# A change to a kernel

A Trainium2 kernel in Tile. Each change is traced through the code before it is run; then its result is given, and at the end why.

## The inputs

From the reference program:

~~~python
kernel_name = 'mk_seq_preln_d1_jaxref_r4_1d669d'
~~~

The reference program's inputs, by name, type and shape:

~~~text
L0_attn_x: float32 [8, 1024, 256]
L0_attn_ln_g: float32 [256]
L0_attn_ln_b: float32 [256]
L0_attn_W_in: float32 [256, 1024]
L0_attn_conv_w: float32 [512, 1, 4]
L0_attn_conv_b: float32 [512]
L0_attn_W_xproj: float32 [512, 96]
L0_attn_W_dt: float32 [64, 512]
L0_attn_b_dt: float32 [512]
L0_attn_A_log: float32 [512, 16]
L0_attn_D_param: float32 [512]
L0_attn_W_out: float32 [512, 256]
L0_ffn_Wg: float32 [256, 8]
L0_ffn_bg: float32 [8]
L0_ffn_W1: float32 [8, 256, 512]
L0_ffn_b1: float32 [8, 512]
L0_ffn_W2: float32 [8, 512, 256]
L0_ffn_b2: float32 [8, 256]
L0_ffn_gamma: float32 [256]
L0_ffn_beta: float32 [256]
~~~

## The kernel

This version passes the check below. Lines that stand in the diff are not repeated here, as marked.

~~~python
from contextlib import ExitStack
import concourse.bass as bass
import concourse.tile as tile
from concourse import mybir
# ... lines 5 to 10 stand in the diff
ALU = mybir.AluOpType
AX = mybir.AxisListType
PSUM = bass.MemoryType.PSUM
DRAM = bass.MemoryType.DRAM
B, L, DM = 8, 1024, 256
NTOK = B * L
DI = 512
NS = 16
DTR = 64
NE = 8
FF = 512
TC = 256
NCH = L // TC
NTT = NTOK // 128
EPS = 1e-5
MT = 256
NMT = (2 * NTOK + NE * (MT - 1)) // MT
RW = 260
WROW = 2308
NROW = NMT * MT
@with_exitstack
def tile_mamba_moe(
    ctx: ExitStack,
    tc: tile.TileContext,
    x, ln_g, ln_b, W_in, conv_w, conv_b, W_xproj, W_dt, b_dt, A_log, D_param, W_out,
    Wg, bg, b2, gamma, beta, wpack,
    c_ident, c_mask, c_su, c_dest, c_k33, c_desc, c_pcol, c_eidx,
    out,
):
    nc = tc.nc
    ve, se, ge, pe = nc.vector, nc.scalar, nc.gpsimd, nc.tensor
    dram = ctx.enter_context(tc.tile_pool(name="dram", bufs=1, space=DRAM))
    x1_d = dram.tile([NTOK, DM], F32, name="x1_d")
    xb_d = dram.tile([NTOK, DM], F32, name="xb_d")
    c_d = dram.tile([NS, NTOK], F32, name="c_d")
    xs_d = dram.tile([NROW, RW], F32, name="xs_d")
    o_d = dram.tile([2 * NTOK, DM], F32, name="o_d")
    keep = ctx.enter_context(tc.tile_pool(name="keep", bufs=1))
    ident = keep.tile([128, 128], F32, name="ident")
    nc.sync.dma_start(ident, c_ident)
    su = keep.tile([128, 128], F32, name="su")
    nc.sync.dma_start(su, c_su)
    ones = keep.tile([128, 128], F32, name="ones")
    ge.memset(ones, 1.0)
    mhalf = keep.tile([128, 16], F32, name="mhalf")
    ge.memset(mhalf, -0.5)
    rc = keep.tile([128, NE], F32, name="rc")
    ve.memset(rc, 0.0)
    desc = keep.tile([128, NE], F32, name="desc")
    nc.sync.dma_start(desc, c_desc)
    dest = keep.tile([128, 2, NTT], I32, name="dest")
    nc.sync.dma_start(dest, c_dest)
    eidx = keep.tile([128, NE], F32, name="eidx")
    nc.sync.dma_start(eidx, c_eidx)
    pcol = keep.tile([128, 1], F32, name="pcol")
    nc.sync.dma_start(pcol, c_pcol)
    k33 = keep.tile([128, 33], F32, name="k33")
    nc.sync.dma_start(k33, c_k33)
    alloc = keep.tile([128, NE], F32, name="alloc")
    ve.memset(alloc, 0.0)
    p0 = keep.tile([128, NE], F32, name="p0")
    ve.memset(p0, 0.0)
    tot = keep.tile([128, 1], F32, name="tot")
    ve.memset(tot, 0.0)
    pex = keep.tile([128, 1], F32, name="pex")
    ve.memset(pex, 0.0)
    def rstd(dst, var, tmp, n):
        ve.tensor_scalar(tmp, var, EPS, None, ALU.add)
# ... lines 79 to 99 stand in the diff
            ve.tensor_tensor(wil, wi, wih.bitcast(F32), ALU.subtract)
            wd = ld.tile([128, DI], F32, name="wd")
            nc.sync.dma_start(wd[0:64], W_dt)
# ... lines 103 to 108 stand in the diff
        nc.sync.dma_start(wo, W_out.rearrange("(k p) f -> p k f", p=128))
        wg = cst.tile([128, 2, NE], F32, name="wg")
        nc.sync.dma_start(wg, Wg.rearrange("(k p) f -> p k f", p=128))
        bgs = cst.tile([128, NE], F32, name="bgs")
        nc.sync.dma_start(bgs, bg.partition_broadcast(128))
        cw = cst.tile([128, 4, 4], F32, name="cw")
        nc.sync.dma_start(cw, conv_w.rearrange("(k p) o f -> p k (o f)", p=128))
        cb = cst.tile([128, 4], F32, name="cb")
        nc.sync.dma_start(cb, conv_b.rearrange("(k p) -> p k", p=128))
        bdt = cst.tile([128, 4], F32, name="bdt")
        nc.sync.dma_start(bdt, b_dt.rearrange("(k p) -> p k", p=128))
        dp = cst.tile([128, 4], F32, name="dp")
        nc.sync.dma_start(dp, D_param.rearrange("(k p) -> p k", p=128))
        lg = cst.tile([128, 2], F32, name="lg")
        nc.sync.dma_start(lg, ln_g.rearrange("(k p) -> p k", p=128))
        lb = cst.tile([128, 2], F32, name="lb")
# ... lines 125 to 134 stand in the diff
        nc.sync.dma_start(
            xs_d.rearrange("(r p) c -> p r c", p=128),
            patt.unsqueeze(1).broadcast_to([128, NROW // 128, RW]),
# ... lines 138 to 187 stand in the diff
                    ch = (pr * 2 + j) * 128
                    n = 0
                    for k in range(2):
# ... lines 191 to 301 stand in the diff
            f = F.pop(c)
            g = sb1.tile([128, 4, TC], F32, name="g")
            for d in range(4):
                ve.scalar_tensor_tensor(g[:, d, :], f["u"][:, d, :], dp[:, d : d + 1], f["ys"][d // 2][:, d % 2, :], ALU.mult, ALU.add)
            ve.tensor_tensor(g, g, f["sz"], ALU.mult)
            yield
            po = psm.tile([128, 2, DM], F32, name="pm")
# ... lines 309 to 314 stand in the diff
            bn = sb2.tile([128, 2, 6], F32, name="bn2")
# ... lines 316 to 324 stand in the diff
            nc.sync.dma_start(xb_d[T0 : T0 + TC, :].rearrange("(i p) d -> p i d", p=128), xb)
            yield
            tp = psm.tile([128, 2, TC], F32, name="pm")
# ... lines 328 to 333 stand in the diff
            pl = psm.tile([128, 2, NE], F32, name="pm")
# ... lines 335 to 340 stand in the diff
            yield
            if q == NCH - 1:
                yield from route(b)
        def route(b):
            lgt = LG.pop(b)
            S8 = [128, 8, NE]
            O = sb1.tile([128, 2, 8, NE], F32, name="O")
            lw = sb1.tile(S8, F32, name="lw")
            t8 = sb1.tile(S8, F32, name="t8")
            mx = sb1.tile([128, 4, 8], F32, name="mx")
            db = desc.unsqueeze(1).broadcast_to(S8)
            cur = lgt
            for k in range(2):
                ve.tensor_reduce(mx[:, k, :], cur, AX.X, ALU.max)
                ve.tensor_tensor(t8, cur, mx[:, k, :].unsqueeze(2).broadcast_to(S8), ALU.is_equal)
                ve.tensor_tensor(t8, t8, db, ALU.mult)
                ve.tensor_reduce(mx[:, 2, :], t8, AX.X, ALU.max)
                ve.tensor_tensor(O[:, k], t8, mx[:, 2, :].unsqueeze(2).broadcast_to(S8), ALU.is_equal)
                if k == 0:
                    ve.tensor_scalar(t8, O[:, 0], -1.0, 1.0, ALU.mult, ALU.add)
                    ve.tensor_tensor(lw, lgt, t8, ALU.mult)
                    ve.scalar_tensor_tensor(lw, O[:, 0], -3.0e38, lw, ALU.mult, ALU.add)
                    cur = lw
            gt = sb1.tile([128, 3, 8], F32, name="gt")
            ve.tensor_tensor(gt[:, 2, :], mx[:, 1, :], mx[:, 0, :], ALU.subtract)
            se.activation(gt[:, 2, :], gt[:, 2, :], AF.Exp)
            ve.tensor_scalar(gt[:, 1, :], gt[:, 2, :], 1.0, None, ALU.add)
            ve.reciprocal(gt[:, 0, :], gt[:, 1, :])
            ve.tensor_tensor(gt[:, 1, :], gt[:, 0, :], gt[:, 2, :], ALU.mult)
            yield
            ve.tensor_tensor(t8, O[:, 0], O[:, 1], ALU.add)
            pp = psm.tile([128, 2, 8, NE], F32, name="pm")
            t8f = t8.rearrange("p i e -> p (i e)")
            pe.matmul(pp[:, 0].rearrange("p i e -> p (i e)"), su, t8f, start=True, stop=True)
            pe.matmul(pp[:, 1].rearrange("p i e -> p (i e)"), ones, t8f, start=True, stop=True)
            cs = sb1.tile([128, NE, 8], F32, name="cs")
            for e in range(NE):
                ve.tensor_tensor_scan(cs[:, e, :], ones[:, 0:8], pp[:, 1, :, e], rc[:, e : e + 1], ALU.mult, ALU.add)
            csv = cs.rearrange("p e i -> p i e")
            ve.tensor_tensor(lw, csv, pp[:, 1], ALU.subtract)
            ve.tensor_tensor(lw, lw, pp[:, 0], ALU.add)
            ve.tensor_copy(rc, cs[:, :, 7])
            yield
            pk = sb1.tile([128, NE, 33], F32, name="pk")
            v = sb1.tile([128, 8, NE], F32, name="v")
            S33 = [128, NE, 33]
            ve.tensor_tensor(pk, rc.unsqueeze(2).broadcast_to(S33), k33.unsqueeze(1).broadcast_to(S33), ALU.is_gt)
            ve.tensor_reduce(v[:, 0, :], pk, AX.X, ALU.add)
            ve.tensor_tensor(v[:, 1, :], v[:, 0, :], alloc, ALU.subtract)
            ve.tensor_tensor_scan(v[:, 2, :], ones[:, 0:NE], v[:, 1, :], tot, ALU.mult, ALU.add)
            ve.tensor_tensor(v[:, 3, :], v[:, 2, :], v[:, 1, :], ALU.subtract)
            ve.tensor_tensor(v[:, 4, :], v[:, 3, :], alloc, ALU.subtract)
            ve.tensor_scalar(v[:, 4, :], v[:, 4, :], float(MT), None, ALU.mult)
            ve.tensor_scalar(v[:, 5, :], alloc, float(MT), None, ALU.mult)
            ve.tensor_tensor(v[:, 6, :], v[:, 4, :], p0, ALU.subtract)
            O2 = sb1.tile(S8, F32, name="O2")
            ve.tensor_tensor(O2, lw, v[:, 5, :].unsqueeze(1).broadcast_to(S8), ALU.is_ge)
            ve.tensor_tensor(O2, O2, v[:, 6, :].unsqueeze(1).broadcast_to(S8), ALU.mult)
            ve.tensor_tensor(O2, O2, p0.unsqueeze(1).broadcast_to(S8), ALU.add)
            ve.tensor_tensor(lw, lw, O2, ALU.add)
            ve.tensor_scalar(v[:, 7, :], v[:, 1, :], 0.0, None, ALU.is_gt)
            ve.tensor_tensor(v[:, 7, :], v[:, 7, :], v[:, 6, :], ALU.mult)
            ve.tensor_tensor(p0, p0, v[:, 7, :], ALU.add)
            ve.tensor_copy(alloc, v[:, 0, :])
            ve.tensor_copy(tot, v[:, 2, NE - 1 : NE])
            ve.tensor_scalar(v[:, 5, :], v[:, 3, :], pcol, None, ALU.is_le)
            ve.tensor_scalar(v[:, 6, :], v[:, 2, :], pcol, None, ALU.is_gt)
            ve.tensor_tensor(v[:, 5, :], v[:, 5, :], v[:, 6, :], ALU.mult)
            ve.tensor_tensor(v[:, 5, :], v[:, 5, :], eidx, ALU.mult)
            ve.tensor_reduce(v[:, 6, 0:1], v[:, 5, :], AX.X, ALU.add)
            ve.tensor_tensor(pex, pex, v[:, 6, 0:1], ALU.add)
            pos = sb1.tile([128, 2, 8], F32, name="pos")
            for k in range(2):
                ve.tensor_tensor(t8, O[:, k], lw, ALU.mult)
                ve.tensor_reduce(pos[:, k, :], t8, AX.X, ALU.add)
            posi = sb2.tile([128, 2, 8], I32, name="posi")
            ve.tensor_copy(posi, pos)
            yield
            for i in range(8):
                row = sb2.tile([128, 2, RW], F32, name="row")
                r0 = b * L + i * 128
                for k in range(2):
                    nc.sync.dma_start(row[:, k, 0:DM], xb_d[r0 : r0 + 128, :])
                ve.memset(row[:, :, 258:260], 0.0)
                ve.tensor_copy(row[:, :, 256:257].bitcast(I32), dest[:, :, b * 8 + i : b * 8 + i + 1])
                ve.tensor_copy(row[:, :, 257:258], gt[:, 0:2, i : i + 1])
                for k in range(2):
                    ge.indirect_dma_start(
                        xs_d, bass.IndirectOffsetOnAxis(ap=posi[:, k, i : i + 1].bitcast(U32), axis=0),
                        row[:, k, :], None,
                    )
# ... lines 432 to 460 stand in the diff
        m3 = p2.enter_context(tc.tile_pool(name="m3", bufs=3))
        q1 = p2.enter_context(tc.tile_pool(name="q1", bufs=2, space=PSUM))
        gam = m1.tile([128, DM], F32, name="gam")
        nc.sync.dma_start(gam, gamma.partition_broadcast(128))
        bet = m1.tile([128, DM], F32, name="bet")
        nc.sync.dma_start(bet, beta.partition_broadcast(128))
        dg = m1.tile([128, 128], F32, name="dg")
        ve.tensor_scalar(dg, ident, pex, None, ALU.mult)
        pw = q1.tile([128, 128], F32, name="pt")
        pe.matmul(pw, ones, dg, start=True, stop=True)
        wf = m1.tile([128, 128], F32, name="wf")
        ve.tensor_scalar(wf, pw, 128.0, pcol, ALU.mult, ALU.add)
        widx = m1.tile([128, 128], I32, name="widx")
        ve.tensor_copy(widx, wf)
        for j in range(NMT):
            wpk = m2.tile([128, WROW], F32, name="wpk")
            ge.indirect_dma_start(wpk, None, wpack, bass.IndirectOffsetOnAxis(ap=widx[:, j : j + 1].bitcast(U32), axis=0))
            xs2 = m3.tile([128, 2, RW], F32, name="xs2")
            nc.sync.dma_start(xs2, xs_d[j * MT : (j + 1) * MT, :].rearrange("(h p) c -> p h c", p=128))
            whi = m2.tile([128, 2048], F32R, name="whi")
            wlo = m2.tile([128, 2048], F32R, name="wlo")
            se.copy(whi, wpk[:, 0:2048])
            ve.tensor_tensor(wlo, wpk[:, 0:2048], whi.bitcast(F32), ALU.subtract)
            pt = q1.tile([128, 2, MT], F32, name="pt")
            for h in range(2):
                for k in range(2):
                    pe.transpose(pt[:, k, h * 128 : (h + 1) * 128], xs2[:, h, k * 128 : (k + 1) * 128], ident)
            xh = m2.tile([128, 2, MT], F32R, name="xh")
            xl = m2.tile([128, 2, MT], F32R, name="xl")
            se.copy(xh, pt)
            ve.tensor_tensor(xl, pt, xh.bitcast(F32), ALU.subtract)
            hf = m2.tile([128, 4, MT], F32, name="hf")
            for f2 in range(2):
                ph = q1.tile([128, 2, MT], F32, name="ph")
                for jj in range(2):
                    fo = (f2 * 2 + jj) * 128
                    n = 0
                    for k in range(2):
                        for w_, x_ in ((wlo, xh), (whi, xl), (whi, xh)):
                            pe.matmul(ph[:, jj, :], w_[:, k * 512 + fo : k * 512 + fo + 128], x_[:, k, :], start=(n == 0), stop=(n == 5))
                            n += 1
                    se.activation(hf[:, f2 * 2 + jj, :], ph[:, jj, :], AF.Relu, bias=wpk[:, 2048 + f2 * 2 + jj : 2049 + f2 * 2 + jj])
            hhi = m2.tile([128, 4, MT], F32R, name="hhi")
            hlo = m2.tile([128, 4, MT], F32R, name="hlo")
            ve.tensor_copy(hhi, hf)
            ve.tensor_tensor(hlo, hf, hhi.bitcast(F32), ALU.subtract)
            po = q1.tile([128, 2, DM], F32, name="po")
            ob = m3.tile([128, 2, DM], F32, name="ob")
            for h in range(2):
                n = 0
                for k in range(4):
                    for h_, w_ in ((hlo, whi), (hhi, wlo), (hhi, whi)):
                        pe.matmul(po[:, h, :], h_[:, k, h * 128 : (h + 1) * 128], w_[:, 1024 + k * 256 : 1280 + k * 256], start=(n == 0), stop=(n == 11))
                        n += 1
                ve.tensor_tensor(ob[:, h, :], po[:, h, :], wpk[:, 2052:2308], ALU.add)
                ge.tensor_scalar(ob[:, h, :], ob[:, h, :], xs2[:, h, 257:258], None, ALU.mult)
                ge.indirect_dma_start(
                    o_d, bass.IndirectOffsetOnAxis(ap=xs2[:, h, 256:257].bitcast(U32), axis=0),
                    ob[:, h, :], None, bounds_check=2 * NTOK - 1, oob_is_err=False,
                )
        for i in range(NTT // 2):
            r = slice(i * 256, i * 256 + 256)
            r2 = slice(NTOK + i * 256, NTOK + i * 256 + 256)
            ld = [m2.tile([128, 2, DM], F32, name=f"ld{k}") for k in range(4)]
            for t, s_ in zip(ld, (o_d[r, :], o_d[r2, :], xb_d[r, :], x1_d[r, :])):
                nc.sync.dma_start(t, s_.rearrange("(i p) d -> p i d", p=128))
            y = m2.tile([128, 2, DM], F32, name="y")
            ve.tensor_tensor(y, ld[0], ld[1], ALU.add)
            ve.tensor_tensor(y, y, ld[2], ALU.add)
            bn = m2.tile([128, 2, 6], F32, name="bn3")
            mv = m2.tile([128, 2, 2], F32, name="mv3")
            for h in range(2):
                ve.bn_stats(bn[:, h, :], y[:, h, :])
                ve.bn_aggr(mv[:, h, :], bn[:, h, :])
            sc = m2.tile([128, 2, 2], F32, name="sc3")
            rstd(sc[:, 0, :], mv[:, :, 1], sc[:, 1, :], 2)
            for h in range(2):
                ve.tensor_scalar(y[:, h, :], y[:, h, :], mv[:, h, 0:1], sc[:, 0, h : h + 1], ALU.subtract, ALU.mult)
            S2 = [128, 2, DM]
            ge.tensor_tensor(y, y, gam.unsqueeze(1).broadcast_to(S2), ALU.mult)
            ge.tensor_tensor(ld[3], ld[3], bet.unsqueeze(1).broadcast_to(S2), ALU.add)
            ve.tensor_tensor(y, y, ld[3], ALU.add)
            nc.sync.dma_start(out.rearrange("b l d -> (b l) d")[r, :].rearrange("(i p) d -> p i d", p=128), y)
_NAMES = {
    "x": "L0_attn_x", "ln_g": "L0_attn_ln_g", "ln_b": "L0_attn_ln_b", "W_in": "L0_attn_W_in",
    "conv_w": "L0_attn_conv_w", "conv_b": "L0_attn_conv_b", "W_xproj": "L0_attn_W_xproj",
    "W_dt": "L0_attn_W_dt", "b_dt": "L0_attn_b_dt", "A_log": "L0_attn_A_log",
    "D_param": "L0_attn_D_param", "W_out": "L0_attn_W_out", "Wg": "L0_ffn_Wg", "bg": "L0_ffn_bg",
    "b2": "L0_ffn_b2", "gamma": "L0_ffn_gamma", "beta": "L0_ffn_beta",
}
def kernel(**inputs):
    import numpy as np
    import concourse.bacc as bacc
    from concourse.bass_utils import run_bass_kernel_spmd
    arrs = {k: np.ascontiguousarray(inputs[v]) for k, v in _NAMES.items()}
    W1 = np.asarray(inputs["L0_ffn_W1"]).reshape(NE, 2, 128, FF).transpose(0, 2, 1, 3).reshape(NE, 128, 1024)
    W2 = np.asarray(inputs["L0_ffn_W2"]).reshape(NE, 4, 128, DM).transpose(0, 2, 1, 3).reshape(NE, 128, 1024)
    b1 = np.asarray(inputs["L0_ffn_b1"]).reshape(NE, 4, 128).transpose(0, 2, 1)
    b2r = np.broadcast_to(np.asarray(inputs["L0_ffn_b2"])[:, None, :], (NE, 128, DM))
    arrs["wpack"] = np.ascontiguousarray(np.concatenate([W1, W2, b1, b2r], axis=2).reshape(NE * 128, WROW))
# ... lines 561 to 567 stand in the diff
    arrs["c_k33"] = np.broadcast_to(np.arange(33, dtype=f) * MT, (128, 33)).copy()
    arrs["c_desc"] = np.broadcast_to(NE - np.arange(NE, dtype=f), (128, NE)).copy()
    arrs["c_pcol"] = p[:, None].astype(f)
    arrs["c_eidx"] = np.broadcast_to(np.arange(NE, dtype=f), (128, NE)).copy()
    nc = bacc.Bacc("TRN2", target_bir_lowering=False, num_devices=1)
    feed, args = {}, {}
    for k, a in arrs.items():
        feed["in_" + k] = a
        args[k] = nc.dram_tensor("in_" + k, a.shape, mybir.dt.from_np(a.dtype), kind="ExternalInput").ap()
    args["out"] = nc.dram_tensor("out_0_dram", (B, L, DM), F32, kind="ExternalOutput").ap()
    with tile.TileContext(nc) as tc:
        tile_mamba_moe(tc, **args)
    r = run_bass_kernel_spmd(nc, [feed], core_ids=[0])
    return r.results[0]["out_0_dram"]
~~~

## The check

Each version is built for the chip and then run in the instruction-level simulator with its race detector on. The run must end, and the outputs must be finite and agree with the reference within bounds. A version can fail by a data race, a semaphore race, a deadlock, NaN or inf, wrong values, a read of memory that it has not written, or a refusal by the build. The simulator fills memory that was never written with NaN and refuses most reads of bytes that still belong to an earlier tile. Tile gives a tile its slot at its first write; tiles of one tag take their slots in the order in which the code first writes them, while other ready work may be reordered; a deadlock over slots is found when the kernel is built.

## Change 1, to the kernel above

~~~diff
--- before.py
+++ after.py
@@ -5,6 +5,7 @@
 from concourse._compat import with_exitstack
 F32 = mybir.dt.float32
 F32R = mybir.dt.float32r
+BF16 = mybir.dt.bfloat16
 I32 = mybir.dt.int32
 U32 = mybir.dt.uint32
 AF = mybir.ActivationFunctionType
@@ -79,21 +80,21 @@
         ge.tensor_tensor(dst, tmp, mhalf[:, :n], ALU.pow)
     with ExitStack() as p1:
         cst = p1.enter_context(tc.tile_pool(name="cst", bufs=1))
-        sb1 = p1.enter_context(tc.tile_pool(name="sb1", bufs=1))
-        sb2 = p1.enter_context(tc.tile_pool(name="sb2", bufs=2))
-        sb3 = p1.enter_context(tc.tile_pool(name="sb3", bufs=3))
+        wdp = p1.enter_context(tc.tile_pool(name="wdp", bufs=3, space=DRAM))
         psb = p1.enter_context(tc.tile_pool(name="psb", bufs=2, space=PSUM))
         psy = p1.enter_context(tc.tile_pool(name="psy", bufs=1, space=PSUM))
         psm = p1.enter_context(tc.tile_pool(name="psm", bufs=2, space=PSUM))
-        identr = cst.tile([128, 128], F32R, name="identr")
-        ve.tensor_copy(identr, ident)
-        mask = cst.tile([128, 32], F32, name="mask")
-        nc.sync.dma_start(mask, c_mask)
+        identb = cst.tile([128, 128], BF16, name="identb")
+        ve.tensor_copy(identb, ident)
+        mask = cst.tile([128, 16, 4], BF16, name="mask")
         wih = cst.tile([128, 2, 2 * DI], F32R, name="wih")
         wil = cst.tile([128, 2, 2 * DI], F32R, name="wil")
         wdh = cst.tile([128, DI], F32R, name="wdh")
         wdl = cst.tile([128, DI], F32R, name="wdl")
         with tc.tile_pool(name="ld", bufs=1) as ld:
+            mf = ld.tile([128, 16], F32, name="mf")
+            nc.sync.dma_start(mf, c_mask)
+            ve.tensor_copy(mask, mf.unsqueeze(2).broadcast_to([128, 16, 4]))
             wi = ld.tile([128, 2, 2 * DI], F32, name="wi")
             nc.sync.dma_start(wi, W_in.rearrange("(k p) f -> p k f", p=128))
             ve.tensor_copy(wih, wi)
@@ -103,6 +104,9 @@
             nc.sync.dma_start(wd[64:128], W_dt)
             ve.tensor_copy(wdh, wd)
             ve.tensor_tensor(wdl, wd, wdh.bitcast(F32), ALU.subtract)
+        sb1 = p1.enter_context(tc.tile_pool(name="sb1", bufs=1))
+        sb2 = p1.enter_context(tc.tile_pool(name="sb2", bufs=2))
+        sb3 = p1.enter_context(tc.tile_pool(name="sb3", bufs=3))
         wx = cst.tile([128, 4, 96], F32, name="wx")
         nc.sync.dma_start(wx, W_xproj.rearrange("(k p) f -> p k f", p=128))
         wo = cst.tile([128, 4, DM], F32, name="wo")
@@ -125,10 +129,10 @@
         nc.sync.dma_start(lb, ln_b.rearrange("(k p) -> p k", p=128))
         Aneg = cst.tile([128, 4, NS], F32, name="Aneg")
         nc.sync.dma_start(Aneg, A_log.rearrange("(k p) f -> p k f", p=128))
-        se.preload_act_table_set("natural_log_exp_and_others")
         se.activation(Aneg, Aneg, AF.Exp)
         ve.tensor_scalar(Aneg, Aneg, -1.0, None, ALU.mult)
         st = cst.tile([128, 4, NS], F32, name="st")
+        xin = cst.tile([128, 4, TC + 3], F32, name="xin")
         patt = cst.tile([128, RW], F32, name="patt")
         ve.memset(patt, 0.0)
         ve.memset(patt[:, 256:257].bitcast(I32), 2 * NTOK)
@@ -138,50 +142,55 @@
         )
         F = {}
         LG = {}
-        prev_xin = [None]
         def front(c):
             b, q = divmod(c, NCH)
             T0 = c * TC
             xt = sb2.tile([128, 2, DM], F32, name="xt")
             nc.sync.dma_start(xt, x[b, q * TC : (q + 1) * TC, :].rearrange("(i p) d -> p i d", p=128))
+            yield
             bn = sb2.tile([128, 2, 6], F32, name="bn")
             mv = sb2.tile([128, 2, 2], F32, name="mv")
             for i in range(2):
                 ve.bn_stats(bn[:, i, :], xt[:, i, :])
+            for i in range(2):
                 ve.bn_aggr(mv[:, i, :], bn[:, i, :])
             sc = sb2.tile([128, 6, 2], F32, name="sc")
             rstd(sc[:, 0, :], mv[:, :, 1], sc[:, 1, :], 2)
+            yield
             ve.tensor_tensor(sc[:, 1, :], sc[:, 0, :], sc[:, 0, :], ALU.mult)
             ve.tensor_tensor(sc[:, 1, :], sc[:, 1, :], mv[:, :, 1], ALU.mult)
-            rstd(sc[:, 2, :], sc[:, 1, :], sc[:, 3, :], 2)
-            ve.tensor_tensor(sc[:, 2, :], sc[:, 2, :], sc[:, 0, :], ALU.mult)
             ve.tensor_scalar(sc[:, 4, :], sc[:, 0, :], 1.0, None, ALU.add)
             ve.tensor_tensor(sc[:, 5, :], sc[:, 0, :], mv[:, :, 0], ALU.mult)
-            hn = sb1.tile([128, 2, DM], F32, name="hn")
+            rstd(sc[:, 2, :], sc[:, 1, :], sc[:, 3, :], 2)
             xs = sb3.tile([128, 2, DM], F32, name="xs")
             for i in range(2):
-                ve.tensor_scalar(hn[:, i, :], xt[:, i, :], mv[:, i, 0:1], sc[:, 2, i : i + 1], ALU.subtract, ALU.mult)
                 ve.tensor_scalar(xs[:, i, :], xt[:, i, :], sc[:, 4, i : i + 1], sc[:, 5, i : i + 1], ALU.mult, ALU.subtract)
             yield
+            ve.tensor_tensor(sc[:, 2, :], sc[:, 2, :], sc[:, 0, :], ALU.mult)
+            for i in range(2):
+                ve.tensor_scalar(xt[:, i, :], xt[:, i, :], mv[:, i, 0:1], sc[:, 2, i : i + 1], ALU.subtract, ALU.mult)
+            yield
             tp = psm.tile([128, 2, TC], F32, name="pm")
             for i in range(2):
                 for k in range(2):
-                    pe.transpose(tp[:, k, i * 128 : (i + 1) * 128], hn[:, i, k * 128 : (k + 1) * 128], ident)
+                    pe.transpose(tp[:, k, i * 128 : (i + 1) * 128], xt[:, i, k * 128 : (k + 1) * 128], ident)
+            yield
             hT = sb1.tile([128, 2, TC], F32, name="hT")
             for k in range(2):
                 se.activation(hT[:, k, :], tp[:, k, :], AF.Identity, scale=lg[:, k : k + 1], bias=lb[:, k : k + 1])
             hh = sb1.tile([128, 2, TC], F32R, name="hh")
             hl = sb1.tile([128, 2, TC], F32R, name="hl")
+            yield
             ve.tensor_copy(hh, hT)
             ve.tensor_tensor(hl, hT, hh.bitcast(F32), ALU.subtract)
-            yield
-            xin = sb2.tile([128, 4, TC + 3], F32, name="xin")
-            sz = sb2.tile([128, 4, TC], F32, name="sz")
             if q == 0:
                 ve.memset(xin[:, :, 0:3], 0.0)
             else:
-                ve.tensor_copy(xin[:, :, 0:3], prev_xin[0][:, :, TC : TC + 3])
-            prev_xin[0] = xin
+                ve.tensor_copy(xin[:, :, 0:3], xin[:, :, TC : TC + 3])
+            yield
+            usz = sb3.tile([128, 8, TC], F32, name="usz")
+            u = usz[:, 0:4, :]
+            pend = []
             for pr in range(4):
                 pm = psm.tile([128, 2, TC], F32, name="pm")
                 for j in range(2):
@@ -191,111 +200,151 @@
                         for w_, h_ in ((wil, hh), (wih, hl), (wih, hh)):
                             pe.matmul(pm[:, j, :], w_[:, k, ch : ch + 128], h_[:, k, :], start=(n == 0), stop=(n == 5))
                             n += 1
+                yield
                 if pr < 2:
                     se.copy(xin[:, 2 * pr : 2 * pr + 2, 3:], pm)
                 else:
-                    se.activation(sz[:, 2 * pr - 4 : 2 * pr - 2, :], pm, AF.Silu)
-                yield
-            u = sb2.tile([128, 4, TC], F32, name="u")
-            for d in range(4):
-                ve.tensor_scalar(u[:, d, :], xin[:, d, 0:TC], cw[:, d, 0:1], cb[:, d : d + 1], ALU.mult, ALU.add)
-                for t in range(1, 4):
-                    ve.scalar_tensor_tensor(u[:, d, :], xin[:, d, t : t + TC], cw[:, d, t : t + 1], u[:, d, :], ALU.mult, ALU.add)
-                yield
-            se.activation(u, u, AF.Silu)
+                    se.copy(usz[:, 2 * pr : 2 * pr + 2, :], pm)
+                if pr >= 1:
+                    for d in (2 * pr - 2, 2 * pr - 1) if pr < 3 else ():
+                        ve.tensor_scalar(u[:, d, :], xin[:, d, 0:TC], cw[:, d, 0:1], cb[:, d : d + 1], ALU.mult, ALU.add)
+                        for t in range(1, 4):
+                            ve.scalar_tensor_tensor(u[:, d, :], xin[:, d, t : t + TC], cw[:, d, t : t + 1], u[:, d, :], ALU.mult, ALU.add)
+            yield
+            se.activation(usz, usz, AF.Silu)
             se.preload_act_table_set("natural_log_exp_and_others")
             yield
             px = psm.tile([128, 2 * TC], F32, name="pm")
             for k in range(4):
                 pe.matmul(px[0:96, 0:TC], wx[:, k, :], u[:, k, :], start=(k == 0), stop=(k == 3))
+            yield
             dts = sb1.tile([128, TC], F32R, name="dts")
             se.copy(dts[0:64], px[0:64, 0:TC])
-            ve.tensor_tensor(dts[64:128], px[0:64, 0:TC], dts[0:64].bitcast(F32), ALU.subtract)
             bc = sb1.tile([128, TC], F32, name="bc")
             se.copy(bc[64:96], px[64:96, 0:TC])
             nc.sync.dma_start(c_d[:, T0 : T0 + TC], bc[80:96])
-            bhl = sb1.tile([128, 8, 2, 2, 32], F32R, name="bhl")
-            bs = bc[64:80].rearrange("p (b t) -> p b t", t=32)
-            for p in range(2):
-                ve.tensor_copy(bhl[64:80, :, p, 0, :], bs)
-                ve.tensor_tensor(bhl[64:80, :, p, 1, :], bs, bhl[64:80, :, p, 0, :].bitcast(F32), ALU.subtract)
+            ve.tensor_tensor(dts[64:128], px[0:64, 0:TC], dts[0:64].bitcast(F32), ALU.subtract)
             yield
             delta = sb2.tile([128, 4, TC], F32, name="delta")
+            w = sb1.tile([128, 4, TC], F32, name="w")
             for pr in range(2):
                 pm = psm.tile([128, 2, TC], F32, name="pm")
                 for j in range(2):
                     d = pr * 2 + j
                     pe.matmul(pm[:, j, :], wdl[:, d * 128 : (d + 1) * 128], dts, start=True, stop=False)
                     pe.matmul(pm[:, j, :], wdh[:, d * 128 : (d + 1) * 128], dts, start=False, stop=True)
+                yield
+                for j in range(2):
+                    d = pr * 2 + j
                     se.activation(delta[:, d, :], pm[:, j, :], AF.Identity, bias=bdt[:, d : d + 1])
-            w = sb1.tile([128, 4, TC], F32, name="w")
+            yield
             ve.tensor_scalar(w, delta, 40.0, None, ALU.min)
+            bhl = sb1.tile([128, 16, 8, 16], BF16, name="bhl")
+            bq = bc[64:80].rearrange("p (k t) -> p k t", t=16)
+            br = sb1.tile([128, 16, 16], F32, name="br")
+            b3 = [16, 16, 3, 16]
+            ve.tensor_copy(bhl[64:80, :, 0:7:3, :], bq.unsqueeze(2).broadcast_to(b3))
+            ve.tensor_tensor(br[64:80], bq, bhl[64:80, :, 0, :], ALU.subtract)
+            ve.tensor_copy(bhl[64:80, :, 1:8:3, :], br[64:80].unsqueeze(2).broadcast_to(b3))
+            b2_ = [16, 16, 2, 16]
+            ve.tensor_tensor(
+                bhl[64:80, :, 2:6:3, :], br[64:80].unsqueeze(2).broadcast_to(b2_), bhl[64:80, :, 1:2, :].broadcast_to(b2_), ALU.subtract
+            )
+            yield
             se.activation(w, w, AF.Exp)
             se.activation(w, w, AF.Ln, bias=1.0)
+            pb = psm.tile([128, 16, NS], F32, name="pm")
+            for tb in range(16):
+                pe.matmul(pb[:, tb, :], bhl[64:80, tb].rearrange("p c t -> p (c t)"), identb[64:80, 64:80], start=True, stop=True)
+            b4 = sb2.tile([128, 16, NS], BF16, name="b4")
+            yield
             ve.tensor_tensor(delta, delta, w, ALU.max)
-            yield
-            ve.tensor_tensor(w, delta, u, ALU.mult)
-            wt = sb1.tile([128, 2, 2, DI], F32R, name="wt")
+            ge.tensor_tensor(w, delta, u, ALU.mult)
+            se.copy(b4, pb)
+            yield
+            wt = sb1.tile([128, 3, 2, DI], BF16, name="wt")
+            wr = sb1.tile([128, DI], F32, name="wr")
+            w_d = wdp.tile([3, TC, DI], BF16, name="w_d")
             for i in range(2):
                 pm = psm.tile([128, DI], F32, name="pm")
                 for d in range(4):
                     pe.transpose(pm[:, d * 128 : (d + 1) * 128], w[:, d, i * 128 : (i + 1) * 128], ident)
+                yield
                 se.copy(wt[:, 0, i, :], pm)
-                ve.tensor_tensor(wt[:, 1, i, :], pm, wt[:, 0, i, :].bitcast(F32), ALU.subtract)
-            w4 = sb2.tile([128, 4, 2, DI], F32R, name="w4")
-            for p in range(2):
-                for q2 in range(2):
-                    r0 = (2 * p + q2) * 32
-                    for j in range(4):
-                        nc.sync.dma_start(w4[r0 : r0 + 32, j].bitcast(F32), wt[32 * j : 32 * j + 32, p].bitcast(F32))
-            pb = psm.tile([128, 8, NS], F32, name="pm")
-            for tb in range(8):
-                pe.matmul(pb[:, tb, :], bhl[64:80, tb].rearrange("p a b t -> p (a b t)"), identr[64:80, 64:80], start=True, stop=True)
-            b4 = sb2.tile([128, 8, NS], F32, name="b4")
-            se.copy(b4, pb)
-            F[c] = dict(u=u, sz=sz, delta=delta, w4=w4, b4=b4, xs=xs)
-            yield
-        def scan_pieces(c):
-            b, q = divmod(c, NCH)
+                ve.tensor_tensor(wr, pm, wt[:, 0, i, :], ALU.subtract)
+                yield
+                se.copy(wt[:, 1, i, :], wr)
+                ve.tensor_tensor(wt[:, 2, i, :], wr, wt[:, 1, i, :], ALU.subtract)
+                for p in range(3):
+                    nc.sync.dma_start(w_d[p, i * 128 : (i + 1) * 128, :], wt[:, p, i, :])
+            yield
+            w4 = sb2.tile([128, 16, DI], BF16, name="w4")
+            for cc in range(8):
+                nc.sync.dma_start(w4[16 * cc : 16 * cc + 16], w_d[cc // 3].rearrange("(k t) d -> t k d", t=16))
+            F[c] = dict(u=u, sz=usz[:, 4:8, :], delta=delta, w4=w4, b4=b4, xs=xs)
+            yield
+        P = {}
+        def pc(i):
+            c, r = divmod(i, 16)
+            return c, r // 4, r % 4
+        def stA(i):
+            c, nq, d = pc(i)
+            a = sb3.tile([128, 4, TC], F32, name="a")
+            for k in range(4):
+                n = nq * 4 + k
+                se.activation(a[:, k, :], F[c]["delta"][:, d, :], AF.Exp, scale=Aneg[:, d, n : n + 1])
+            P[i] = dict(a=a)
+        def stR(i):
+            c, nq, d = pc(i)
             T0 = c * TC
+            n0 = nq * 4
+            cbc = sb2.tile([128, 4, TC], F32, name="cbc")
+            nc.sync.dma_start(cbc, c_d[n0 : n0 + 4, T0 : T0 + TC].partition_broadcast(128))
+            R = sb2.tile([128, 16, 16, 4], BF16, name="R")
+            RS = [128, 16, 16, 4]
+            ve.tensor_tensor(
+                R, F[c]["b4"][:, :, n0 : n0 + 4].unsqueeze(2).broadcast_to(RS), mask.unsqueeze(1).broadcast_to(RS), ALU.mult
+            )
+            F[c]["R", nq] = R
+            F[c]["C", nq] = cbc
+        def stB(i):
+            c, nq, d = pc(i)
+            R = F[c]["R", nq]
+            w4 = F[c]["w4"]
+            pb = psb.tile([128, TC * 4], F32, name="pb")
+            for tb in range(16):
+                pe.matmul(
+                    pb[:, tb * 64 : (tb + 1) * 64],
+                    w4[:, tb, d * 128 : (d + 1) * 128],
+                    R[:, tb].rearrange("p t n -> p (t n)"),
+                    start=True, stop=True,
+                )
+            P[i]["pb"] = pb
+        def stS(i):
+            c, nq, d = pc(i)
+            q = c % NCH
+            n0 = nq * 4
+            f = P[i]
+            s = sb3.tile([128, 4, TC], F32, name="s")
+            for k in range(4):
+                init = 0.0 if q == 0 else st[:, d, n0 + k : n0 + k + 1]
+                ve.tensor_tensor_scan(s[:, k, :], f["a"][:, k, :], f["pb"][:, k : TC * 4 : 4], init, ALU.mult, ALU.add)
+            if q < NCH - 1:
+                ve.tensor_copy(st[:, d, n0 : n0 + 4], s[:, :, TC - 1])
+            p = sb3.tile([128, 4, TC], F32, name="p")
+            ge.tensor_tensor(p, s, F[c]["C", nq], ALU.mult)
+            f["p"] = p
+        def stY(i):
+            c, nq, d = pc(i)
             f = F[c]
-            ys = [psy.tile([128, 2, TC], F32, name=f"py{h}") for h in range(2)]
-            f["ys"] = ys
-            for nq in range(4):
-                n0 = nq * 4
-                cbc = sb2.tile([128, 4, TC], F32, name="cbc")
-                nc.sync.dma_start(cbc, c_d[n0 : n0 + 4, T0 : T0 + TC].partition_broadcast(128))
-                R = sb2.tile([128, 8, 32, 4], F32R, name="R")
-                ve.tensor_tensor(
-                    R,
-                    f["b4"][:, :, n0 : n0 + 4].unsqueeze(2).broadcast_to([128, 8, 32, 4]),
-                    mask.unsqueeze(1).unsqueeze(3).broadcast_to([128, 8, 32, 4]),
-                    ALU.mult,
+            if nq == 0 and d == 0:
+                f["ys"] = [psy.tile([128, 2, TC], F32, name=f"py{h}") for h in range(2)]
+            p = P.pop(i)["p"]
+            for k in range(4):
+                pe.matmul(
+                    f["ys"][d // 2][:, d % 2, :], ident, p[:, k, :],
+                    start=(nq == 0 and k == 0 and d % 2 == 0), stop=(nq == 3 and k == 3 and d % 2 == 1),
                 )
-                for d in range(4):
-                    a = sb2.tile([128, 4, TC], F32, name="a")
-                    for k in range(4):
-                        se.activation(a[:, k, :], f["delta"][:, d, :], AF.Exp, scale=Aneg[:, d, n0 + k : n0 + k + 1])
-                    pb = psb.tile([128, TC * 4], F32, name="pb")
-                    for tb in range(8):
-                        i, j = divmod(tb, 4)
-                        pe.matmul(
-                            pb[:, tb * 128 : (tb + 1) * 128],
-                            f["w4"][:, j, i, d * 128 : (d + 1) * 128],
-                            R[:, tb].rearrange("p t n -> p (t n)"),
-                            start=True, stop=True,
-                        )
-                    s = sb2.tile([128, 4, TC], F32, name="s")
-                    for k in range(4):
-                        init = 0.0 if q == 0 else st[:, d, n0 + k : n0 + k + 1]
-                        ve.tensor_tensor_scan(s[:, k, :], a[:, k, :], pb[:, k : TC * 4 : 4], init, ALU.mult, ALU.add)
-                    if q < NCH - 1:
-                        ve.tensor_copy(st[:, d, n0 : n0 + 4], s[:, :, TC - 1])
-                    p = sb2.tile([128, 4, TC], F32, name="p")
-                    ge.tensor_tensor(p, s, cbc, ALU.mult)
-                    for k in range(4):
-                        pe.matmul(ys[d // 2][:, d % 2, :], ident, p[:, k, :], start=(nq == 0 and k == 0 and d % 2 == 0), stop=(nq == 3 and k == 3 and d % 2 == 1))
-                    yield
         def post(c):
             b, q = divmod(c, NCH)
             T0 = c * TC
@@ -309,6 +358,8 @@
             for i in range(2):
                 for d in range(4):
                     pe.matmul(po[:, i, :], g[:, d, i * 128 : (i + 1) * 128], wo[:, d, :], start=(d == 0), stop=(d == 3))
+            yield
+            yield
             x1 = sb2.tile([128, 2, DM], F32, name="x1")
             ve.tensor_tensor(x1, po, f["xs"], ALU.add)
             nc.sync.dma_start(x1_d[T0 : T0 + TC, :].rearrange("(i p) d -> p i d", p=128), x1)
@@ -316,9 +367,11 @@
             mv = sb2.tile([128, 2, 2], F32, name="mv2")
             for i in range(2):
                 ve.bn_stats(bn[:, i, :], x1[:, i, :])
+            for i in range(2):
                 ve.bn_aggr(mv[:, i, :], bn[:, i, :])
             sc = sb2.tile([128, 2, 2], F32, name="sc2")
             rstd(sc[:, 0, :], mv[:, :, 1], sc[:, 1, :], 2)
+            yield
             xb = sb2.tile([128, 2, DM], F32, name="xb")
             for i in range(2):
                 ve.tensor_scalar(xb[:, i, :], x1[:, i, :], mv[:, i, 0:1], sc[:, 0, i : i + 1], ALU.subtract, ALU.mult)
@@ -328,6 +381,7 @@
             for i in range(2):
                 for k in range(2):
                     pe.transpose(tp[:, k, i * 128 : (i + 1) * 128], xb[:, i, k * 128 : (k + 1) * 128], ident)
+            yield
             xbT = sb1.tile([128, 2, TC], F32, name="xbT")
             se.copy(xbT, tp)
             yield
@@ -335,6 +389,8 @@
             for i in range(2):
                 for k in range(2):
                     pe.matmul(pl[:, i, :], xbT[:, k, i * 128 : (i + 1) * 128], wg[:, k, :], start=(k == 0), stop=(k == 1))
+            yield
+            yield
             if q == 0:
                 LG[b] = sb2.tile([128, 8, NE], F32, name="lgt")
             ve.tensor_tensor(LG[b][:, 2 * q : 2 * q + 2, :], pl, bgs.unsqueeze(1).broadcast_to([128, 2, NE]), ALU.add)
@@ -432,29 +488,35 @@
                 if i % 2:
                     yield
         NC_ = B * NCH
-        for _ in front(0):
-            pass
-        bg_work = []
-        def pump(n):
-            for _ in range(n):
-                while bg_work:
-                    try:
-                        next(bg_work[0])
-                        break
-                    except StopIteration:
-                        bg_work.pop(0)
-                if not bg_work:
-                    return
-        for c in range(NC_):
-            if c + 1 < NC_:
-                bg_work.append(front(c + 1))
-            for _ in scan_pieces(c):
-                pump(2)
-            while bg_work:
-                pump(1)
-            bg_work.append(post(c))
-        while bg_work:
-            pump(1)
+        NP = NC_ * 16
+        active = []
+        def pump():
+            for g_ in list(active):
+                if next(g_, "end") == "end":
+                    active.remove(g_)
+        with tc.manual_schedule():
+            for g_ in (front(0),):
+                for _ in g_:
+                    pass
+            LEAD = 30
+            for i in range(-2 - LEAD + 16, NP + 3):
+                if (i + LEAD) % 16 == 0 and 1 <= (i + LEAD) // 16 < NC_:
+                    active.append(front((i + LEAD) // 16))
+                if 0 <= i + 2 < NP:
+                    stA(i + 2)
+                if 0 <= i + 1 < NP:
+                    if (i + 1) % 4 == 0:
+                        stR(i + 1)
+                    stB(i + 1)
+                if 0 <= i < NP:
+                    stS(i)
+                if 0 <= i - 2 < NP:
+                    stY(i - 2)
+                    if (i - 2) % 16 == 15:
+                        active.append(post((i - 2) // 16))
+                pump()
+            while active:
+                pump()
     with ExitStack() as p2:
         m1 = p2.enter_context(tc.tile_pool(name="m1", bufs=1))
         m2 = p2.enter_context(tc.tile_pool(name="m2", bufs=2))
@@ -561,7 +623,7 @@
     f = np.float32
     p = np.arange(128)
     arrs["c_ident"] = np.eye(128, dtype=f)
-    arrs["c_mask"] = (p[:, None] % 32 == np.arange(32)[None, :]).astype(f)
+    arrs["c_mask"] = (p[:, None] % 16 == np.arange(16)[None, :]).astype(f)
     arrs["c_su"] = (p[:, None] < p[None, :]).astype(f)
     tok = np.arange(NTT)[None, :] * 128 + p[:, None]
     arrs["c_dest"] = np.stack([tok, tok + NTOK], axis=1).astype(np.int32)
~~~

### Trace

1. The hunks, in order.
   - BF16 is added. `sb1`, `sb2` and `sb3` open after `ld` closes. DRAM pool `wdp` (bufs 3) is new.
   - `identr` becomes bf16 `identb`; `mask` becomes bf16 [128,16,4].
   - The early table preload goes. `xin` becomes one tile in `cst`.
   - `front` is cut into more yields; `u` and `sz` merge into `usz` (sb3). B and w are split into three bf16 parts. `w4` is loaded through DRAM `w_d`.
   - `scan_pieces` becomes `stA`, `stR`, `stB`, `stS` and `stY`; tags `a`, `s` and `p` get three slots.
   - `post` gets extra yields. The driver runs under `tc.manual_schedule()` with `LEAD = 30`.
   - `c_mask` is now modulo 16.

2. PSUM space. `psb` holds 2 tiles of 4096 B, which is 4 banks. `psy` has two tags, 2 banks. `psm` has 2 banks. Total 8 of 8.

3. SBUF space, in bytes rounded to 32.
   - `keep`: 2528.
   - `cst`: identb 256, mask 128, wih+wil 16384, wdh+wdl 4096, wx 1536, wo 4096, small ones 320, Aneg+st 512, xin 4160, patt 1056. Sum 32544.
   - `sb1`: hT, hh, hl 6144; dts+bc 2048; w 4096; bhl 4096; br 1024; wt 6144; wr 2048; g 4096; xbT 2048; route tiles 3136. Sum 34880.
   - `sb2`: xt 2048, small 160, delta 4096, b4 512, w4 16384, cbc 4096, R 2048, x1 2048, small 128, xb 2048, lgt 256, posi 64, row 2080. Sum 35968, twice is 71936.
   - `sb3`: xs 2048, usz 8192, a, s, p 12288. Sum 22528, three times is 67584.
   - Total 209472. The Trainium skill (SBUF page) gives about 208 KiB usable, 212992. It fits by about 3,400 B, with `ld` closed before `sb1` opens.

4. The bf16 product. `bhl` slots 0,3,6 hold the high part of B, 1,4,7 the middle, 2,5 (`2:6:3`) the low. `w_d[cc // 3]` gives w parts 0,0,0,1,1,1,2,2. The pairs are hh, hm, hl, mh, mm, ml, lh, lm; only ll is missing, which is negligible. All eight groups are written, so partitions 0 to 127 of `w4` and of `b4` are covered.

5. Indices. The transposing matmul takes `bhl[64:80, tb]` as 16 by 128 and `identb[64:80, 64:80]`: both bf16, both starting at partition 64. Output row is c*16+t. `w4` row 16*cc+t comes from token k*16+t. `mask` keeps t equal to p % 16. `pb` column is tb*64+t*4+n, and `f["pb"][:, k : TC*4 : 4]` reads time order. One matmul covers 256 B, so none crosses a bank. Each `start=True` clears only bits and nothing in `pb` accumulates, so the data stay.

6. Operand legality. `br - bhl[..,1:2,:]` has both SBUF inputs at partition 64. Vector instructions that read PSUM take one PSUM input. Pool's `ge.tensor_tensor(w, delta, u)` and its `p` product touch SBUF only. The DMAs of `wt` and `w_d` are bf16 to bf16, no cast, on sync. These are legal.

7. Timing of `front(c)`. It has 27 yields; step k runs in iteration 16c-31+k. Step 27, which sets `F[c]`, is at 16c-4; `stA(16c)` is at 16c-2. Front 0 is fully run first; front 1 starts at i = -14, inside a range starting at -16. No key is read before it exists.

8. Timing of `post(c)`. Step k runs at 16c+16+k. Step 1 reads `ys` at 16c+17; the next chunk's `stY`, which writes new `py` tiles, is at 16c+18. The last `stS` of c is at 16c+15, before `F.pop`. `psy` with one buffer is in order.

9. Slot lifetimes.
   - `usz`: first write 16c-21, last read 16c+17, reuse 16c+27.
   - `delta`: last read 16c+13, reuse 16c+18.
   - `b4`: last read 16c+11, reuse 16c+22.
   - `w4`: last read 16c+14, reuse 16c+28.
   - `xs`: last read in post step 4 at 16c+20; front(c+3) step 3 writes in the same iteration. Post was appended at 16c+17, front(c+3) at 16c+18, so post runs first.
   - `cbc`: last read 4n+3, reuse 4n+7.
   - `a`, `s`, `p`: `p(i)` needs `stY(i-3)`, emitted at i-1.

10. `xin` with one buffer. The head copy reads columns 256 to 258 and writes 0 to 2, disjoint. The convolutions finish at step 11; the next front reaches step 7 sixteen iterations later, at its own step 7 after this front's step 22. Closed.

11. Tag `pm`, two slots, modulo 16. Front tiles live at 6-7, 9-10, 10-11, 11-12, 12-13, 15-0, 1-2, 2-3, 5-6, 7-8, 9-10; post tiles at 2-4, 6-7, 8-10. At 2, the older front reads before it writes and post adds one: two live. At 7 the list order is front(c'), post(c'-2), front(c'+1). Front(c') step 22 writes a third tile while post's `tp` and front(c'+1)'s `tp` are unread in emission order. At 9, `pl`, the i=1 transposes and pair 0 are three, and `pl` is read only at 10.

12. Does that close a cycle? At 7, PE's transposes wait for `se.copy(xbT, tp)` on ScalarE, whose input was written at 6; nothing ScalarE issues before it needs the blocked transposes. At 9, PE waits for a slot that Vector's work at 10 frees, at the latest its add of `pl`. Vector work ahead of it is `stR`, `stS(i)`, whose `stB(i)` was emitted in iteration 9 before the pump, and `wr` from transposes ahead of the blocked write. Pool's `p(i)` needs `stY(i-3)`, also earlier. With per-engine order there is no cycle. If `manual_schedule` fixes one global order, the slot would never come free in the build; the printed lines do not say.

13. Route. `pp` at step 12 is written and read inside one step, beside one front tile: two live. Its `sb1` tiles recur only every fourth chunk.

14. DRAM. `w_d` and `c_d` are pool tiles, so the writes through sync and the later reads get completion waits; rows 0 to 255 of all three parts are written by `i` 0 and 1 before `w4` is loaded.

15. Weighing. Values, legality, coverage and lifetimes close. The riskiest new access is the third `pm` tile, which closes only through `se.copy(xbT, tp)` and Vector's reads of `pm` tiles at 10 being free to proceed on their own engines. The forecast is a pass, with a slot deadlock at build as the main alternative, then the narrow SBUF margin.

Verdict before the run: it passes the check (chance of passing: 66 in 100).

### Result

The version passed the check.

## Why change 1 passed

A near version deadlocked:

~~~text
DeadlockException: Deadlock detected!
Tile usz_972 (needed by I-1080, InstTensorScalarPtr from kernel.py::210) is waiting for a slot of tag 'usz' (without tag= or offset=, a tile's tag is its name) of pool 'sb2' (bufs=2); all of that tag's slots are held by usz_207, usz_411.
Tile pb_1171 (needed by I-1172, InstMatmult from kernel.py::316) is waiting for a slot of tag 'pb' (without tag= or offset=, a tile's tag is its name) of pool 'psb' (bufs=2); all of that tag's slots are held by pb_1045, pb_1106.
If the tiles on a line above must be live at the same time, raise bufs= for their tag or give some of them another tag.
  line 640, in kernel: with tile.TileContext(nc) as tc:
~~~

From that version to this one:

~~~diff
--- before.py
+++ after.py
@@ -81,7 +81,4 @@
     with ExitStack() as p1:
         cst = p1.enter_context(tc.tile_pool(name="cst", bufs=1))
-        sb1 = p1.enter_context(tc.tile_pool(name="sb1", bufs=1))
-        sb2 = p1.enter_context(tc.tile_pool(name="sb2", bufs=2))
-        sb3 = p1.enter_context(tc.tile_pool(name="sb3", bufs=3))
         wdp = p1.enter_context(tc.tile_pool(name="wdp", bufs=3, space=DRAM))
         psb = p1.enter_context(tc.tile_pool(name="psb", bufs=2, space=PSUM))
@@ -108,4 +105,7 @@
             ve.tensor_copy(wdh, wd)
             ve.tensor_tensor(wdl, wd, wdh.bitcast(F32), ALU.subtract)
+        sb1 = p1.enter_context(tc.tile_pool(name="sb1", bufs=1))
+        sb2 = p1.enter_context(tc.tile_pool(name="sb2", bufs=2))
+        sb3 = p1.enter_context(tc.tile_pool(name="sb3", bufs=3))
         wx = cst.tile([128, 4, 96], F32, name="wx")
         nc.sync.dma_start(wx, W_xproj.rearrange("(k p) f -> p k f", p=128))
@@ -189,5 +189,5 @@
                 ve.tensor_copy(xin[:, :, 0:3], xin[:, :, TC : TC + 3])
             yield
-            usz = sb2.tile([128, 8, TC], F32, name="usz")
+            usz = sb3.tile([128, 8, TC], F32, name="usz")
             u = usz[:, 0:4, :]
             pend = []
~~~

The tightest point is the life of `usz`. Counting yields, `front(c)` first writes it in iteration 16c-21, with the convolution's `ve.tensor_scalar(u[:, d, :], ...)`. `post(c)` last reads it at 16c+17, for `g`. With two slots, chunk c+2 writes at 16c+11, six iterations before that read.

The near version's message shows this: `usz_972`, needed by an `InstTensorScalarPtr`, waits while `usz_207` and `usz_411` hold both slots, likely chunks 2, 0 and 1. Write and freeing reads are both Vector work, the write first, so Vector waits on itself. Its scans stop too, hence the line for `pb_1171`.

`usz = sb3.tile(...)` moves reuse to 16c+27, after the read. That costs 8192 B more per partition. Opening `sb1`, `sb2` and `sb3` after `ld` closes pays for it: the sum is 209472 B against about 212,800 B usable, while keeping `ld`'s 10304 B beside them would give 219776 B (not run).

The deciding rule comes from the message and the stated slot rule: a tile's first write needs a free slot, and the release that frees that slot may not stand behind that write. The `pm` crowding differs: the waiting writes are TensorE's, while ScalarE and Vector free the slots.

On a chip. No chip run of this version is shown, and a pass in the simulator leaves that open.

The trace in hindsight. The forecast was right. Step 9 decided it: `usz` "first write 16c-21, last read 16c+17, reuse 16c+27", with step 3's sum of 209472 B; both recount correctly. Step 12 rested on a guess about `tc.manual_schedule()`; the pass settles that a third `pm` tile emitted before a release on another engine does not block the build. Step 15 named that `pm` place as riskiest, whereas the near run shows the fault at `usz`, which step 9 had closed. The pass also settles the margin of about 3,400 B.

To carry over. When a kernel is software-pipelined under a manual schedule, count for each tag the iteration of its last read and of the first write that reuses its slot, above all where one engine does both, and then add up the SBUF that the extra slot costs.
